# A change to a kernel

A Trainium2 kernel in Tile for eight cores. Each change is traced through the code before it is run; then its result is given, and at the end why.

## The inputs

From the reference program:

~~~python
kernel_name = 'mk_sandwich_d1_jaxref_r4_050e3d'
_drawn_inputs = setup_float32
def setup_float32(seed: int=0):
    np.random.seed(seed)
    _w = jnp.asarray
    def _L0_attn_setup():
        import jax, jax.numpy as jnp
        import numpy as np
        H = 1024
        D = H // 4
        key = jax.random.key(0)
        k1, k2, k3, k4, k5 = jax.random.split(key, 5)
        x = jax.random.normal(k1, (4, 1024, H), dtype=jnp.float32)
        s_in = 1.0 / np.sqrt(H)
        Wqkv = jax.random.normal(k2, (H, 3 * D), dtype=jnp.float32) * s_in
        bqkv = jax.random.normal(k3, (3 * D,), dtype=jnp.float32) * 0.01
        Wo = jax.random.normal(k4, (D, H), dtype=jnp.float32) * (1.0 / np.sqrt(D))
        bo = jax.random.normal(k5, (H,), dtype=jnp.float32) * 0.01
        return {'x': x, 'Wqkv': Wqkv, 'bqkv': bqkv, 'Wo': Wo, 'bo': bo}
    _L0_attn_in = _L0_attn_setup()
    def _L0_ffn_setup():
        import jax, jax.numpy as jnp
        import numpy as np
        D = 1024
        F = 2752
        B, S = (4, 512)
        key = jax.random.key(0)
        k_x, k_g, k_u, k_d = jax.random.split(key, 4)
        scale = 0.02
        return {'x': jax.random.normal(k_x, (B, S, D), dtype=jnp.float32), 'W_gate': jax.random.normal(k_g, (F, D), dtype=jnp.float32) * scale, 'W_up': jax.random.normal(k_u, (F, D), dtype=jnp.float32) * scale, 'W_down': jax.random.normal(k_d, (D, F), dtype=jnp.float32) * scale}
    _L0_ffn_in = _L0_ffn_setup()
    _d = {'L0_attn_x': _L0_attn_in['x'], 'L0_attn_Wqkv': _L0_attn_in['Wqkv'], 'L0_attn_bqkv': _L0_attn_in['bqkv'], 'L0_attn_Wo': _L0_attn_in['Wo'], 'L0_attn_bo': _L0_attn_in['bo'], 'L0_ffn_W_gate': _L0_ffn_in['W_gate'], 'L0_ffn_W_up': _L0_ffn_in['W_up'], 'L0_ffn_W_down': _L0_ffn_in['W_down']}
    _x0 = _d['L0_attn_x']
    _d['L0_attn_x'] = jax.random.normal(jax.random.fold_in(jax.random.key(0), 1), (1, 2048, 1024), dtype=_x0.dtype)
    del _x0
    return _d
def setup_float32(seed=0):
    import zlib
    import numpy as np
    out = dict(_drawn_inputs(seed))
    spreads = {}
    factors = {}
    for name, (base, spread) in spreads.items():
        noise = np.random.default_rng([zlib.crc32(name.encode()), seed]).standard_normal(out[name].shape)
        drawn = base * np.exp(spread * noise) if base else spread * noise
        out[name] = jnp.asarray(drawn.astype(out[name].dtype))
    for name, factor in factors.items():
        out[name] = (out[name] * factor).astype(out[name].dtype)
    return out
def setup_inputs():
    return {k: jnp.asarray(v).astype(jnp.bfloat16) for k, v in setup_float32(0).items()}
~~~

## The kernel

This version passes the check below.

~~~python
import contextlib
from concourse import mybir
from concourse.libnrt import get_dma_mask_from_physical, logical_to_physical_core_id
from concourse.libnrt import PhysicalAddress
from concourse.masks import make_identity
BF = mybir.dt.bfloat16
F32 = mybir.dt.float32
ACT = mybir.ActivationFunctionType
ALU = mybir.AluOpType
AX = mybir.AxisListType
CORES = ("core_a", "core_b", "hbm")
GROUP = [list(range(8))]
P = 128
NT = 22
CH = [0, 8, 14, 22]
D1 = 11
EPS = 1e-5
OUT_ENGINES = 8
def input_shard_spec():
    return {
        "L0_attn_x": (None, CORES, None),
        "L0_ffn_W_gate": (None, CORES),
        "L0_ffn_W_up": (None, CORES),
        "L0_ffn_W_down": (CORES, None),
    }
def route_to_first(arm):
    first = arm.logical - arm.logical % 8
    dst = logical_to_physical_core_id(first, arm.node_id_4 & 1, trn_type="TRN2")
    mask = get_dma_mask_from_physical(arm.pa.phys, dst)
    taken = [e for e in range(16) if mask >> e & 1][-OUT_ENGINES:]
    assert len(taken) == OUT_ENGINES
    pa = PhysicalAddress.from_phys(dst, node_id=arm.node_id_4)
    return pa, sum(1 << e for e in taken)
def kernel(tc, ins, outs):
    nc = tc.nc
    out = outs[0]
    x_in = ins["L0_attn_x"]
    wqkv_in, bqkv_in = ins["L0_attn_Wqkv"], ins["L0_attn_bqkv"]
    wo_in, bo_in = ins["L0_attn_Wo"], ins["L0_attn_bo"]
    wg_in, wu_in, wd_in = ins["L0_ffn_W_gate"], ins["L0_ffn_W_up"], ins["L0_ffn_W_down"]
    ET = mybir.EngineType
    def after(inst, earlier, why):
        tc.add_manual_dep(inst.ins, earlier.ins.name,
                          mybir.DependencyInfo(mybir.DependencyClass.Sync, mybir.DependencyReason.DATA), reason=why)
    es = contextlib.ExitStack()
    with es:
        keep = es.enter_context(tc.sbuf_pool(name="keep", bufs=1))
        natp = es.enter_context(tc.sbuf_pool(name="natp", bufs=1))
        ps_s = es.enter_context(tc.psum_pool(name="ps_s", bufs=4))
        ps_t = es.enter_context(tc.psum_pool(name="ps_t", bufs=2))
        ps_a = es.enter_context(tc.psum_pool(name="ps_a", bufs=2))
        ev_g = keep.tile([P, 8, 2752], BF, name="ev_g")
        ev_u = keep.tile([P, 8, 2752], BF, name="ev_u")
        ev_d = keep.tile([P, 8, NT, P], BF, name="ev_d")
        ev_k = keep.tile([P, 8, 2, 256], BF, name="ev_k")
        ev_v = keep.tile([P, 8, 2, 256], BF, name="ev_v")
        wt1 = keep.tile([P, 2, D1 * P], BF, name="wt1")
        wt2 = keep.tile([P, 2, D1 * P], BF, name="wt2")
        nat2 = keep.tile([P, NT * P], BF, name="nat2")
        xb = keep.tile([P, 2, 1024], BF, name="xb")
        qt = keep.tile([P, 2, 256], BF, name="qt")
        vst = keep.tile([P, 2, 256], BF, name="vst")
        bo2 = keep.tile([2, 1024], BF, name="bo2")
        bv = keep.tile([P, 256], BF, name="bv")
        bqk_b = keep.tile([P, 4], BF, name="bqk_b")
        bqk = keep.tile([P, 4], F32, name="bqk")
        ident = keep.tile([P, P], BF, name="ident")
        mhalf = keep.tile([P, 1], F32, name="mhalf")
        stats = keep.tile([P, 2, 12], F32, name="stats")
        mv = keep.tile([P, 2, 3, 2], F32, name="mv")
        rs = keep.tile([P, 2, 3, 1], F32, name="rs")
        mx = keep.tile([P, 2, 7], F32, name="mx")
        sm = keep.tile([P, 2, 8], F32, name="sm")
        hl = keep.tile([P, 2, 2], BF, name="hl")
        cv = keep.tile([P, 2, 4], F32, name="cv")
        wo = natp.tile([P, 2, 1024], BF, tag="wo", name="wo")
        nat0 = natp.tile([P, NT * P], BF, tag="n0", name="nat0")
        nat1 = natp.tile([P, NT * P], BF, tag="n1", name="nat1")
        xn = wt2[:, :, 0:1024]
        es.enter_context(tc.manual_schedule(engines={ET.PE, ET.Activation, ET.DVE, ET.Pool, ET.SP}))
        def flat(ap):
            return ap.rearrange("p a b -> p (a b)")
        def load_nat(dst, src, c, at=0):
            j0, j1 = CH[c], min(CH[c + 1], 21)
            done = nc.sync.dma_start(out=dst[:, (j0 - at) * P:(j1 - at) * P].rearrange("p (j d) -> p j d", j=j1 - j0),
                                     in_=src[0:2688, :].rearrange("(p j) d -> p j d", j=21)[:, j0:j1, :])
            if c == 2:
                nc.sync.dma_start(out=dst[0:64, (21 - at) * P:(22 - at) * P], in_=src[2688:2752, :])
            return done
        def ln_half(t, h, src, eps=None):
            nc.vector.bn_stats(stats[:, t, 6 * h:6 * h + 6], src)
            if h == 1 and eps is None:
                nc.vector.tensor_scalar_add(stats[:, t, 2:3], stats[:, t, 2:3], 1024.0 * EPS)
            elif h == 1:
                nc.vector.tensor_tensor(out=stats[:, t, 2:3], in0=stats[:, t, 2:3], in1=eps, op=ALU.add)
        def inv_sqrt(dst, src):
            nc.gpsimd.tensor_tensor(out=dst, in0=src, in1=mhalf[:], op=ALU.pow)
        def ln_finish(t, i):
            nc.vector.bn_aggr(mv[:, t, i, :], stats[:, t, :])
            inv_sqrt(rs[:, t, i, :], mv[:, t, i, 1:2])
        def transpose8(dst, src_blocks, copies, pool=ps_t, tag="pt"):
            n = len(src_blocks) // len(copies)
            pt = pool.tile([P, 8, P], BF, tag=tag, name="pt")
            for j, s in enumerate(src_blocks):
                nc.tensor.transpose(pt[:, j, :], s, ident[:])
            for i, copy in enumerate(copies):
                copy(dst[:, i * n:(i + 1) * n, :], pt[:, i * n:(i + 1) * n, :])
        coll = tc.collective(
            replica_groups=GROUP, shared_outs=[ev_k[:], ev_v[:], ev_g[:], ev_u[:], ev_d[:]], sems=12)
        def bcast(i, dst, src):
            inc = cc.remote_dma_broadcast_einops(dst, src, remote_sem=cc.sems[i], repeat="R p f -> S p R f")
            cc.wait_inc(cc.sems[i], inc, acquire=[dst])
        with tc.sbuf_pool(name="early", bufs=1) as ep:
            wqkv = ep.tile([P, 8, 768], BF, name="wqkv")
            xnT = ep.tile([P, 8, 256], BF, name="xnT")
            kst = ep.tile([P, 2, 256], BF, name="kst")
            wq_src = wqkv_in.rearrange("(k p) f -> p k f", p=P)
            def load_w(c):
                nc.sync.dma_start(out=wqkv[:, :, c * 256:(c + 1) * 256], in_=wq_src[:, :, c * 256:(c + 1) * 256])
            for t in range(2):
                for eng, hs in ((nc.sync, slice(0, 512)), (nc.scalar, slice(512, 1024))):
                    eng.dma_start(out=xb[:, t, hs], in_=x_in[0, t * P:(t + 1) * P, hs])
            load_nat(nat0, wg_in, 0)
            load_nat(nat1, wu_in, 0)
            load_w(1)
            load_w(0)
            load_w(2)
            load_nat(nat0, wg_in, 1)
            wo_load = nc.sync.dma_start(out=wo[:], in_=wo_in.rearrange("(k p) c -> p k c", p=P))
            load_nat(nat1, wu_in, 1)
            nc.scalar.dma_start(out=bqk_b[:], in_=bqkv_in[0:512].rearrange("(k p) -> p k", p=P))
            nc.scalar.dma_start(out=bv[:], in_=bqkv_in[512:768].unsqueeze(0).broadcast_to([P, 256]))
            nc.scalar.dma_start(out=bo2[:], in_=bo_in[:].unsqueeze(0).broadcast_to([2, 1024]))
            nc.vector.memset(kst[:], 0.0)
            warm = ps_s.tile([P, 512], F32, tag="s", name="warm")
            def warm_up(n):
                for i in range(n):
                    nc.tensor.matmul(warm[:], lhsT=kst[:, 0, 0:P], rhs=flat(kst[:]), start=True, stop=True)
            warm_up(9)
            make_identity(nc, ident[:])
            nc.gpsimd.memset(mhalf[:], -0.5)
            cc = coll.__enter__()
            def gu_part(slot, natt, c, copy, pool=ps_t, tag="pt", at=0):
                lo, hi = CH[c], CH[c + 1]
                for j0 in range(lo, hi, 8):
                    j1 = min(j0 + 8, hi)
                    pt = pool.tile([P, 8, P], BF, tag=tag, name="pt")
                    for j in range(j0, j1):
                        if j < 21:
                            nc.tensor.transpose(pt[:, j - j0, :], natt[:, (j - at) * P:(j - at + 1) * P], ident[:])
                        else:
                            nc.tensor.transpose(pt[:, j - j0, 0:64], natt[0:64, (j - at) * P:(j - at + 1) * P],
                                                ident[0:64, 0:64])
                    n = min(j1 * P, 2752) - j0 * P
                    done = copy(slot[:, (j0 - lo) * P:(j0 - lo) * P + n], flat(pt[:])[:, 0:n])
                return done
            def gu_send(slot, sem, ev, c):
                lo, hi = CH[c], CH[c + 1]
                w = min(hi * P, 2752) - lo * P
                bcast(sem, ev[:, :, lo * P:lo * P + w], slot[:, 0:w])
            gu_part(wt1[:, 0, :], nat0, 0, nc.scalar.copy, ps_a, "acc")
            gu_part(wt1[:, 1, :], nat1, 0, nc.scalar.copy, ps_a, "acc")
            ln_half(0, 0, xb[:, 0, 0:512])
            ln_half(0, 1, xb[:, 0, 512:1024])
            ln_half(1, 0, xb[:, 1, 0:512])
            ln_finish(0, 0)
            ln_half(1, 1, xb[:, 1, 512:1024])
            ln_finish(1, 0)
            nc.gpsimd.tensor_copy(bqk[:], bqk_b[:])
            for t in range(2):
                nc.vector.tensor_scalar(out=xn[:, t, :], in0=xb[:, t, :], scalar1=mv[:, t, 0, 0:1],
                                        scalar2=rs[:, t, 0, :], op0=ALU.subtract, op1=ALU.mult)
            for t in range(2):
                transpose8(xnT[:, :, t * P:(t + 1) * P], [xn[:, t, k * P:(k + 1) * P] for k in range(8)],
                           [nc.vector.tensor_copy])
            for t in range(2):
                kps = ps_s.tile([P, 2, P], F32, tag="s", name="kps")
                for dh in range(2):
                    for k in range(8):
                        nc.tensor.matmul(kps[:, dh, :], lhsT=wqkv[:, k, 256 + dh * P:256 + (dh + 1) * P],
                                         rhs=xnT[:, k, t * P:(t + 1) * P], start=(k == 0), stop=(k == 7))
                for dh in range(2):
                    kdone = nc.scalar.activation(kst[:, t, dh * P:(dh + 1) * P], kps[:, dh, :], ACT.Identity,
                                                 bias=bqk[:, 2 + dh:3 + dh])
                bcast(t, ev_k[:, :, t, :], kst[:, t, :])
            after(wo_load, kdone, "K first")
            for dh in range(2):
                qps = ps_s.tile([P, 256], F32, tag="s", name="qps")
                for k in range(8):
                    nc.tensor.matmul(qps[:], lhsT=wqkv[:, k, dh * P:(dh + 1) * P],
                                     rhs=xnT[:, k, :], start=(k == 0), stop=(k == 7))
                nc.scalar.activation(qt[:, dh, :], qps[:], ACT.Identity, bias=bqk[:, dh:dh + 1])
            def value_rows(t):
                vps = ps_a.tile([P, 256], F32, tag="acc", name="vps")
                for k in range(8):
                    nc.tensor.matmul(vps[:], lhsT=xnT[:, k, t * P:(t + 1) * P],
                                     rhs=wqkv[:, k, 512:768], start=(k == 0), stop=(k == 7))
                nc.vector.tensor_tensor(out=vst[:, t, :], in0=vps[:], in1=bv[:], op=ALU.add)
                bcast(2 + t, ev_v[:, :, t, :], vst[:, t, :])
            value_rows(0)
            def one_bank():
                return ps_s.tile([P, 512], F32, tag="s", name="s")
            def scores(t, i):
                s = one_bank()
                for dh in range(2):
                    nc.tensor.matmul(s[:], lhsT=qt[:, dh, t * P:(t + 1) * P],
                                     rhs=ev_k[:, 2 * i:2 * i + 2, :, dh * P:(dh + 1) * P],
                                     start=(dh == 0), stop=(dh == 1))
                return s
            def row_max(t, i, s):
                nc.vector.reduce_max(mx[:, t, i:i + 1], s[:], axis=AX.X)
                if i == 1:
                    nc.vector.tensor_scalar(out=mx[:, t, 4:5], in0=mx[:, t, 0:1], scalar1=mx[:, t, 1:2],
                                            scalar2=-1.0 / 16.0, op0=ALU.max, op1=ALU.mult)
                elif i > 1:
                    nc.vector.scalar_tensor_tensor(out=mx[:, t, 8 - i:9 - i], in0=mx[:, t, i:i + 1], scalar=-1.0 / 16.0,
                                                   in1=mx[:, t, 4:5] if i == 2 else mx[:, t, 6:7],
                                                   op0=ALU.mult, op1=ALU.min)
            sA, prA, sB, prB = [], [], [], []
            for i in range(4):
                sA.append(scores(0, i))
                row_max(0, i, sA[i])
            value_rows(1)
            gu_send(wt1[:, 0, :], 4, ev_g, 0)
            gu_send(wt1[:, 1, :], 5, ev_u, 0)
        lp = es.enter_context(tc.sbuf_pool(name="late", bufs=1, reuse_waits="tile"))
        prT = lp.tile([P, 16, P], BF, tag="prT", name="prT")
        oT = lp.tile([P, 2, P], BF, name="oT")
        denT = lp.tile([2, P], BF, name="denT")
        att = [None, None]
        x2 = [None, None]
        def exps(t, c, s):
            pr = lp.tile([P, 1024], BF, tag="pr", bufs=2, name="pr")
            for b in range(2):
                i = 2 * c + b
                nc.scalar.activation(pr[:, b * 512:(b + 1) * 512], s[i][:], ACT.Exp, bias=mx[:, t, 4 + c:5 + c],
                                     scale=1.0 / 16.0, accum_out=sm[:, t, i:i + 1])
            return pr
        def rescale(t, pr):
            nc.vector.tensor_scalar_mul(pr[:], pr[:], sm[:, t, 4:5])
        def factor(t):
            nc.scalar.activation(sm[:, t, 4:5], mx[:, t, 4:5], ACT.Exp, bias=mx[:, t, 5:6], scale=-1.0)
        def filler(n, pool=ps_t, tag="pt"):
            pt = pool.tile([P, 512], F32, tag=tag, name="filler")
            for i in range(n):
                nc.tensor.matmul(pt[:], lhsT=qt[:, 0, 0:P], rhs=flat(qt[:]), start=True, stop=True)
        def prob_T(g, pr, copies, pool=ps_t, tag="pt"):
            transpose8(prT[:, 8 * g:8 * g + 8, :], [pr[:, j * P:(j + 1) * P] for j in range(8)], copies, pool, tag)
        def denominators(t):
            den, part = sm[:, t, 5:6], sm[:, t, 7:8]
            nc.vector.tensor_tensor(out=part, in0=sm[:, t, 2:3], in1=sm[:, t, 3:4], op=ALU.add)
            nc.vector.tensor_tensor(out=den, in0=sm[:, t, 0:1], in1=sm[:, t, 1:2], op=ALU.add)
            yield
            nc.vector.scalar_tensor_tensor(out=den, in0=den, scalar=sm[:, t, 4:5], in1=part,
                                           op0=ALU.mult, op1=ALU.add)
            yield
            nc.vector.tensor_copy(hl[:, t, 0:1], den)
            nc.vector.scalar_tensor_tensor(out=sm[:, t, 6:7], in0=den, scalar=1024.0 * EPS, in1=den,
                                           op0=ALU.mult, op1=ALU.mult)
            yield
            nc.vector.tensor_tensor(out=hl[:, t, 1:2], in0=den, in1=hl[:, t, 0:1], op=ALU.subtract)
            nc.vector.tensor_scalar_mul(part, sm[:, t, 6:7], -1.0 / 1024.0)
            yield
        def den_row(t, copy, pool=ps_t, tag="pt"):
            dps = pool.tile([P, P], F32, tag=tag, name="dps")
            nc.tensor.matmul(dps[0:2, :], lhsT=hl[:, t, :], rhs=ident[:], start=True, stop=True)
            copy(denT[:], dps[0:2, :])
        def values(ops, copies, first=0, between=None):
            for dh in range(2):
                for i in range(16):
                    kb = (first + i) % 16
                    if between is not None and dh == 1 and i == 12:
                        between()
                    nc.tensor.matmul(ops[dh], lhsT=ev_v[:, kb // 2, kb % 2, dh * P:(dh + 1) * P],
                                     rhs=prT[:, kb, :], start=(i == 0), stop=(i == 15))
            for dh in range(2):
                copies[dh](oT[:, dh, :], ops[dh])
        def project(z):
            for h in range(2):
                hs = slice(h * 512, (h + 1) * 512)
                nc.tensor.matmul(z[h], lhsT=denT[:], rhs=bo2[:, hs], start=True, stop=False)
                for dh in range(2):
                    nc.tensor.matmul(z[h], lhsT=oT[:, dh, :], rhs=wo[:, dh, hs], start=False, stop=(dh == 1))
            return z
        def norm_steps(t, z):
            x2[t] = lp.tile([P, 1024], F32, name=f"x2_{t}")
            r1, mean1 = rs[:, t, 1, :], mv[:, t, 1, 0:1]
            for h in range(2):
                ln_half(t, h, z[h], eps=sm[:, t, 6:7])
                yield "moments"
            ln_finish(t, 1)
            yield "normed"
            for h in range(2):
                hs = slice(h * 512, (h + 1) * 512)
                nc.vector.scalar_tensor_tensor(out=x2[t][:, hs], in0=z[h], scalar=mean1, in1=xb[:, t, hs],
                                               op0=ALU.subtract, op1=ALU.mult, accum_out=cv[:, t, h:h + 1])
                yield "products"
            nc.vector.tensor_scalar(out=cv[:, t, 2:3], in0=cv[:, t, 0:1], scalar1=cv[:, t, 1:2],
                                    scalar2=2.0 / 1024.0, op0=ALU.add, op1=ALU.mult)
            nc.vector.tensor_scalar_add(cv[:, t, 3:4], mv[:, t, 0, 1:2], 1.0)
            yield "cov"
            nc.vector.scalar_tensor_tensor(out=cv[:, t, 2:3], in0=r1, scalar=sm[:, t, 7:8], in1=cv[:, t, 2:3],
                                           op0=ALU.mult, op1=ALU.add)
            nc.vector.scalar_tensor_tensor(out=mv[:, t, 2, 0:1], in0=mean1, scalar=r1, in1=mv[:, t, 0, 0:1],
                                           op0=ALU.mult, op1=ALU.add)
            yield "small"
            nc.vector.scalar_tensor_tensor(out=mv[:, t, 2, 1:2], in0=cv[:, t, 2:3], scalar=r1, in1=cv[:, t, 3:4],
                                           op0=ALU.mult, op1=ALU.add)
            inv_sqrt(rs[:, t, 2, :], mv[:, t, 2, 1:2])
            for h in range(2):
                hs = slice(h * 512, (h + 1) * 512)
                nc.vector.scalar_tensor_tensor(out=x2[t][:, hs], in0=z[h], scalar=r1,
                                               in1=xb[:, t, hs], op0=ALU.mult, op1=ALU.add)
                yield "residual"
            xn2 = lp.tile([P, 1024], BF, tag="pr", bufs=2, name="xn2")
            nc.vector.tensor_scalar(out=xn2[:], in0=x2[t][:], scalar1=mv[:, t, 2, 0:1],
                                    scalar2=rs[:, t, 2, :], op0=ALU.subtract, op1=ALU.mult)
            yield "applied"
            if t == 0:
                att[0] = lp.tile([P, 8, P], BF, name="xn2T0")
            else:
                att[1] = n1b[:, CH[2] * P:CH[2] * P + 1024].rearrange("p (k r) -> p k r", k=8)
            transpose8(att[t][:, :, :], [xn2[:, k * P:(k + 1) * P] for k in range(8)],
                       [nc.vector.tensor_copy, nc.scalar.copy])
            nc.vector.tensor_scalar(out=mx[:, t, 0:1], in0=mv[:, t, 1, 0:1], scalar1=rs[:, t, 1, :],
                                    scalar2=-1.0, op0=ALU.mult, op1=ALU.mult)
            yield "transposed"
            nc.scalar.activation(x2[t][:], x2[t][:], ACT.Identity, bias=mx[:, t, 0:1])
            yield "shifted"
        prA.append(exps(0, 0, sA))
        factor(0)
        prA.append(exps(0, 1, sA))
        filler(3)
        for i in range(2):
            sB.append(scores(1, i))
        rescale(0, prA[0])
        for g in range(2):
            prob_T(g, prA[g], [nc.vector.tensor_copy])
        for i in range(2, 4):
            sB.append(scores(1, i))
        den0, den1 = denominators(0), denominators(1)
        next(den0)
        row_max(1, 0, sB[0])
        next(den0)
        row_max(1, 1, sB[1])
        next(den0)
        next(den0)
        values([ps_a.tile([P, P], F32, tag="acc", name="ops")[:] for _ in range(2)],
               [nc.scalar.copy, nc.vector.tensor_copy], between=lambda: den_row(0, nc.vector.tensor_copy))
        prB.append(exps(1, 0, sB))
        row_max(1, 2, sB[2])
        zA = project([ps_t.tile([P, 512], F32, tag="pt", name="z")[:] for _ in range(2)])
        chain0, chain1 = norm_steps(0, zA), None
        row_max(1, 3, sB[3])
        factor(1)
        prB.append(exps(1, 1, sB))
        def run(chain, to):
            while next(chain, to) != to:
                pass
        run(chain0, "normed")
        def evac_later(*args):
            pending.append(args)
        pending = []
        gu_part(wt2[:, 0, :], nat0, 1, evac_later, ps_s, "s")
        prob_T(1, prB[1], [nc.scalar.copy], ps_a, "acc")
        rescale(1, prB[0])
        prob_T(0, prB[0], [nc.scalar.copy], ps_a, "acc")
        nc.scalar.copy(*pending.pop())
        gu_send(wt2[:, 0, :], 6, ev_g, 1)
        next(den1)
        run(chain0, "products")
        next(den1)
        run(chain0, "products")
        next(den1)
        run(chain0, "cov")
        next(den1)
        run(chain0, "residual")
        gu_part(wt2[:, 1, :], nat1, 1, evac_later, ps_a, "acc")
        opsB = [one_bank()[:, 0:P] for _ in range(2)]
        values(opsB, [nc.scalar.copy, nc.scalar.copy], first=8)
        nc.scalar.copy(*pending.pop())
        den_row(1, nc.scalar.copy, ps_a, "acc")
        run(chain0, "transposed")
        zB = project([one_bank()[:] for _ in range(2)])
        chain1 = norm_steps(1, zB)
        last = natp.tile([P, 2, 1024], BF, tag="wo", name="last")
        natc = [last[:, i, :] for i in range(2)]
        load_nat(natc[0], wg_in, 2, at=CH[2])
        load_nat(natc[1], wu_in, 2, at=CH[2])
        nc.sync.dma_start(out=nat2[:, 0:2752], in_=wd_in[:, :])
        gu_send(wt2[:, 1, :], 7, ev_u, 1)
        ht = natp.tile([P, NT * P], BF, tag="n0", name="ht")
        n1b = natp.tile([P, NT * P], BF, tag="n1", name="n1b")
        def hid(t, j):
            return n1b[:, j * P:(j + 1) * P] if t == 1 and j < CH[2] else ht[:, j * P:(j + 1) * P]
        def gate_up(t, jp):
            gu = ps_a.tile([P, 4, P], F32, tag="acc", name="gu")
            for q, ev in ((0, ev_g), (2, ev_u)):
                for jj in range(2):
                    j = jp + jj
                    f0 = min(j * P, 2752 - P)
                    for k in range(8):
                        nc.tensor.matmul(gu[:, q + jj, :], lhsT=ev[:, k, f0:f0 + P],
                                         rhs=att[t][:, k, :], start=(k == 0), stop=(k == 7))
            th = lp.tile([P, 2, P], F32, tag="th", bufs=2, name="th")
            src = n1b if t == 1 and jp < CH[2] else ht
            dst = src[:, jp * P:(jp + 2) * P].rearrange("p (a b) -> p a b", b=P)
            nc.scalar.activation(th[:], gu[:, 0:2, :], ACT.Tanh, scale=0.5)
            nc.vector.scalar_tensor_tensor(out=th[:], in0=th[:], scalar=1.0, in1=gu[:, 0:2, :],
                                           op0=ALU.add, op1=ALU.mult)
            nc.vector.tensor_tensor(out=dst, in0=th[:], in1=gu[:, 2:4, :], op=ALU.mult)
        def d_part(c):
            lo, hi = (0, D1) if c == 0 else (D1, NT)
            if c == 1:
                nc.vector.memset(wt2[0:64, c, 10 * P:11 * P], 0.0)
            for j0 in range(lo, hi, 8):
                j1 = min(j0 + 8, hi)
                pt = ps_t.tile([P, 8, P], BF, tag="pt", name="pt")
                for j in range(j0, j1):
                    if j < 21:
                        src = nat2[:, 0:2688].rearrange("d (p j) -> d j p", j=21)[:, j, :]
                        nc.tensor.transpose(pt[:, j - j0, :], src, ident[:])
                    else:
                        nc.tensor.transpose(pt[:, j - j0, :], nat2[:, 2624:2752], ident[:])
                full = min(j1, 21) - j0
                nc.scalar.mul(wt2[:, c, (j0 - lo) * P:(j0 - lo + full) * P], flat(pt[:, 0:full, :]), 0.5)
                if j1 == NT:
                    nc.scalar.mul(wt2[64:P, c, 10 * P:11 * P], pt[64:P, full, :], 0.5)
            bcast(10 + c, ev_d[:, :, lo:hi, :].rearrange("p r t d -> p r (t d)"), wt2[:, c, :])
        def down(t):
            y = []
            for h in range(2):
                y.append(ps_s.tile([P, 512], F32, tag="s", name="y"))
                for j in range(NT):
                    nc.tensor.matmul(y[h][:], lhsT=hid(t, j),
                                     rhs=ev_d[:, 4 * h:4 * h + 4, j, :], start=(j == 0), stop=(j == NT - 1))
                ln_half(t, h, y[h][:])
            return y
        def finish_steps(t, y):
            ln_finish(t, 0)
            zy = lp.tile([P, 1024], F32, tag="prT", name="zy")
            nc.vector.tensor_scalar_mul(mx[:, t, 1:2], mv[:, t, 0, 0:1], -1.0)
            quarters = [slice(q * 256, (q + 1) * 256) for q in range(4)]
            for qs in quarters[:2]:
                nc.vector.tensor_scalar(out=zy[:, qs], in0=y[0][:, qs], scalar1=mv[:, t, 0, 0:1], scalar2=None,
                                        op0=ALU.subtract)
            nc.scalar.activation(zy[:, 512:1024], y[1][:], ACT.Identity, bias=mx[:, t, 1:2])
            yield
            yo = lp.tile([P, 1024], BF, tag="pr", bufs=2, name="yo")
            orow = out[0].rearrange("(r t p) d -> t p r d", r=8, t=2)[t]
            for qs in quarters:
                nc.vector.scalar_tensor_tensor(out=yo[:, qs], in0=zy[:, qs], scalar=rs[:, t, 0, :],
                                               in1=x2[t][:, qs], op0=ALU.mult, op1=ALU.add)
            lands = [ev_k[:, :, 0, :], ev_k[:, :, 1, :], ev_v[:, :, 0, :], ev_v[:, :, 1, :]]
            parts = [(0, 0, 64), (0, 64, P), (1, 0, P), (2, 0, P), (3, 0, P)]
            with tc.collective(replica_groups=GROUP, shared_outs=[ev_k[:], ev_v[:]], sems=len(parts),
                               alternate_barrier_sems=True) as co:
                for arm in tc.SwitchCoreId([ET.Pool], n=256):
                    pa, mask = route_to_first(arm)
                    rank = arm.logical % 8
                    for i, (q, p0, p1) in enumerate(parts):
                        co.remote_dma(lands[q][p0:p1, rank], yo[p0:p1, quarters[q]], remote_sem=co.sems[i],
                                      pid=pa.pnc, routing_id=pa.rid, dma_engine_mask=mask)
                    if rank == 0:
                        for i, (q, p0, p1) in enumerate(parts):
                            co.wait_inc(co.sems[i], 8 * OUT_ENGINES, acquire=[lands[q][p0:p1]])
            for q, p0, p1 in parts:
                nc.sync.dma_start(out=orow[p0:p1, :, quarters[q]], in_=lands[q][p0:p1])
            yield
        def gate_up_chunk(t, c, between=()):
            between = list(between)
            for jp in range(CH[c], CH[c + 1], 2):
                gate_up(t, jp)
                if between:
                    between.pop(0)()
            for rest in between:
                rest()
        def steps(chain, n):
            def go():
                for _ in range(n):
                    next(chain, None)
            return go
        def both(a, b):
            def go():
                a()
                b()
            return go
        def third_g():
            gu_part(wt1[:, 0, :], natc[0], 2, nc.scalar.copy, at=CH[2])
            gu_send(wt1[:, 0, :], 8, ev_g, 2)
        def third_u():
            gu_part(wt1[:, 1, :], natc[1], 2, nc.scalar.copy, at=CH[2])
            gu_send(wt1[:, 1, :], 9, ev_u, 2)
        gate_up_chunk(0, 0, [steps(chain1, 2)] * 4)
        gate_up_chunk(0, 1, [steps(chain1, 2), third_g, both(steps(chain1, 1), third_u)])
        gate_up_chunk(1, 0, [both(steps(chain0, 9), steps(chain1, 9)), lambda: d_part(0), lambda: d_part(1)])
        gate_up_chunk(1, 1)
        coll.__exit__(None, None, None)
        gate_up_chunk(0, 2)
        fin0 = finish_steps(0, down(0))
        next(fin0)
        gate_up_chunk(1, 2, [steps(fin0, 1), steps(fin0, 9)])
        for _ in finish_steps(1, down(1)):
            pass
~~~

## The check

Each version is built for the chip and then run in the instruction-level simulator with its race detector on. The run must end, and the outputs must be finite and agree with the reference within bounds. A version can fail by a data race, a semaphore race, a deadlock, NaN or inf, wrong values, a read of memory that it has not written, or a refusal by the build. The simulator fills memory that was never written with NaN and refuses most reads of bytes that still belong to an earlier tile. Tile gives a tile its slot at its first write; tiles of one tag take their slots in the order in which the code first writes them, while other ready work may be reordered; a deadlock over slots is found when the kernel is built.

## Change 1, to the kernel above

~~~diff
--- before.py
+++ after.py
@@ -15,6 +15,7 @@
 CH = [0, 8, 14, 22]
 D1 = 11
 EPS = 1e-5
+STEPS = [(0, 64, 2), (64, 32, 1), (96, 32, 1)]
 OUT_ENGINES = 8
 def input_shard_spec():
     return {
@@ -59,9 +60,9 @@
         nat2 = keep.tile([P, NT * P], BF, name="nat2")
         xb = keep.tile([P, 2, 1024], BF, name="xb")
         qt = keep.tile([P, 2, 256], BF, name="qt")
-        vst = keep.tile([P, 2, 256], BF, name="vst")
+        vst = keep.tile([P, 2, 256], BF, tag="vst", name="vst")
         bo2 = keep.tile([2, 1024], BF, name="bo2")
-        bv = keep.tile([P, 256], BF, name="bv")
+        bv = keep.tile([P, 256], BF, tag="bv", name="bv")
         bqk_b = keep.tile([P, 4], BF, name="bqk_b")
         bqk = keep.tile([P, 4], F32, name="bqk")
         ident = keep.tile([P, P], BF, name="ident")
@@ -389,6 +390,15 @@
         load_nat(natc[1], wu_in, 2, at=CH[2])
         nc.sync.dma_start(out=nat2[:, 0:2752], in_=wd_in[:, :])
         gu_send(wt2[:, 1, :], 7, ev_u, 1)
+        folds = {64: keep.tile([P, P], F32, tag="bv", name="fold"), 32: None}
+        tail = keep.tile([P, P + 32], F32, tag="vst", name="tail")
+        folds[32] = tail[:, 0:P]
+        for rows, fold in folds.items():
+            same = fold[:].rearrange("p (b c) -> p b c", c=rows)
+            for g in range(P // rows):
+                ps = slice(g * rows, (g + 1) * rows)
+                nc.gpsimd.tensor_scalar_mul(same[ps], ident[ps, ps].unsqueeze(1).broadcast_to([rows, P // rows, rows]),
+                                            1.0 / 1024.0)
         ht = natp.tile([P, NT * P], BF, tag="n0", name="ht")
         n1b = natp.tile([P, NT * P], BF, tag="n1", name="n1b")
         def hid(t, j):
@@ -436,37 +446,99 @@
                                      rhs=ev_d[:, 4 * h:4 * h + 4, j, :], start=(j == 0), stop=(j == NT - 1))
                 ln_half(t, h, y[h][:])
             return y
-        def finish_steps(t, y):
-            ln_finish(t, 0)
-            zy = lp.tile([P, 1024], F32, tag="prT", name="zy")
-            nc.vector.tensor_scalar_mul(mx[:, t, 1:2], mv[:, t, 0, 0:1], -1.0)
-            quarters = [slice(q * 256, (q + 1) * 256) for q in range(4)]
-            for qs in quarters[:2]:
-                nc.vector.tensor_scalar(out=zy[:, qs], in0=y[0][:, qs], scalar1=mv[:, t, 0, 0:1], scalar2=None,
-                                        op0=ALU.subtract)
-            nc.scalar.activation(zy[:, 512:1024], y[1][:], ACT.Identity, bias=mx[:, t, 1:2])
+        lands = [ev_k[:, :, 0, :], ev_k[:, :, 1, :], ev_v[:, :, 0, :], ev_v[:, :, 1, :]]
+        lands_b = [flat(wt1[:])[:, 0:2048], flat(wt2[:])[:, 0:2048], nat2[:, 0:2048], flat(xb[:])]
+        lands_b = [land.rearrange("p (r c) -> p r c", r=8) for land in lands_b]
+        zy = lp.tile([P, 4, 256], F32, tag="prT", name="zy")
+        def to_first(co, sem, land, src):
+            for arm in tc.SwitchCoreId([ET.Pool], n=256):
+                pa, mask = route_to_first(arm)
+                rank = arm.logical % 8
+                co.remote_dma(land[:, rank], src, remote_sem=sem, pid=pa.pnc, routing_id=pa.rid, dma_engine_mask=mask)
+                if rank == 0:
+                    co.wait_inc(sem, 8 * OUT_ENGINES, acquire=[land])
+        out_coll = tc.collective(replica_groups=GROUP, shared_outs=[ev_k[:], ev_v[:], wt1[:], wt2[:], nat2[:], xb[:]],
+                                 sems=8, alternate_barrier_sems=True)
+        def finish_steps(y):
+            ln_finish(0, 0)
+            nc.vector.tensor_scalar_mul(mx[:, 0, 1:2], mv[:, 0, 0, 0:1], -1.0)
+            yield
+            for q in range(4):
+                nc.scalar.activation(zy[:, q, :], y[q // 2][:, (q % 2) * 256:(q % 2 + 1) * 256], ACT.Identity,
+                                     bias=mx[:, 0, 1:2])
             yield
             yo = lp.tile([P, 1024], BF, tag="pr", bufs=2, name="yo")
-            orow = out[0].rearrange("(r t p) d -> t p r d", r=8, t=2)[t]
-            for qs in quarters:
-                nc.vector.scalar_tensor_tensor(out=yo[:, qs], in0=zy[:, qs], scalar=rs[:, t, 0, :],
-                                               in1=x2[t][:, qs], op0=ALU.mult, op1=ALU.add)
-            lands = [ev_k[:, :, 0, :], ev_k[:, :, 1, :], ev_v[:, :, 0, :], ev_v[:, :, 1, :]]
-            parts = [(0, 0, 64), (0, 64, P), (1, 0, P), (2, 0, P), (3, 0, P)]
-            with tc.collective(replica_groups=GROUP, shared_outs=[ev_k[:], ev_v[:]], sems=len(parts),
-                               alternate_barrier_sems=True) as co:
-                for arm in tc.SwitchCoreId([ET.Pool], n=256):
-                    pa, mask = route_to_first(arm)
-                    rank = arm.logical % 8
-                    for i, (q, p0, p1) in enumerate(parts):
-                        co.remote_dma(lands[q][p0:p1, rank], yo[p0:p1, quarters[q]], remote_sem=co.sems[i],
-                                      pid=pa.pnc, routing_id=pa.rid, dma_engine_mask=mask)
-                    if rank == 0:
-                        for i, (q, p0, p1) in enumerate(parts):
-                            co.wait_inc(co.sems[i], 8 * OUT_ENGINES, acquire=[lands[q][p0:p1]])
-            for q, p0, p1 in parts:
-                nc.sync.dma_start(out=orow[p0:p1, :, quarters[q]], in_=lands[q][p0:p1])
-            yield
+            orow = out[0].rearrange("(r t p) d -> t p r d", r=8, t=2)[0]
+            for q in range(4):
+                qs = slice(q * 256, (q + 1) * 256)
+                nc.vector.scalar_tensor_tensor(out=yo[:, qs], in0=zy[:, q, :], scalar=rs[:, 0, 0, :],
+                                               in1=x2[0][:, qs], op0=ALU.mult, op1=ALU.add)
+                if q % 2:
+                    yield
+            for q in range(4):
+                to_first(co, co.sems[q], lands[q], yo[:, q * 256:(q + 1) * 256])
+            for q in range(4):
+                nc.sync.dma_start(out=orow[:, :, q * 256:(q + 1) * 256], in_=lands[q])
+            yield
+        def residual_in_steps():
+            x2s = natp.tile([P, 1024], F32, tag="wo", name="x2s")
+            for i, (r0, n, _) in enumerate(STEPS):
+                w, at = n * 8, r0 * 8
+                for g in range(P // n):
+                    nc.sync.dma_start(out=x2s[g * n:(g + 1) * n, at:at + w], in_=x2[1][r0:r0 + n, g * w:(g + 1) * w])
+            return x2s
+        def down_in_steps(x2s):
+            yo = lp.tile([P, 1024], BF, tag="pr", bufs=2, name="yo")
+            orow = out[0].rearrange("(k t r) c -> t r k c", k=8, t=2)[1]
+            sent = iter(range(4))
+            def multiply(step, y, j0, j1):
+                r0, n, _ = STEPS[step]
+                w = n * 8
+                for j in range(j0, j1):
+                    for g in range(P // n):
+                        lo = g * w // P
+                        nc.tensor.matmul(y[g * n:(g + 1) * n, 0:w], lhsT=hid(1, j)[:, r0:r0 + n],
+                                         rhs=ev_d[:, lo:lo + w // P, j, :], start=(j == 0), stop=(j == NT - 1),
+                                         tile_position=(0, g * n))
+            def moments(step, y):
+                at, w = STEPS[step][0] * 8, STEPS[step][1] * 8
+                m = tail[:, P + 8 * step:P + 8 * step + 8]
+                nc.scalar.activation(yo[:, at:at + w], y[:, 0:w], ACT.Square, accum_out=m[:, 1:2])
+                nc.vector.reduce_sum(m[:, 0:1], y[:, 0:w], axis=AX.X)
+            def norm(step, y):
+                r0, n, sends = STEPS[step]
+                at, w = r0 * 8, n * 8
+                m = tail[:, P + 8 * step:P + 8 * step + 8]
+                f = ps_t.tile([P, 2], F32, tag="pt", name="f")
+                nc.tensor.matmul(f[:], lhsT=folds[n][:], rhs=m[:, 0:2], start=True, stop=True)
+                mean, var, r = (m[:, i:i + 1] for i in (2, 3, 4))
+                nc.vector.tensor_copy(m[:, 2:4], f[:])
+                nc.vector.scalar_tensor_tensor(out=var, in0=mean, scalar=mean, in1=var, op0=ALU.mult, op1=ALU.subtract)
+                nc.vector.tensor_scalar(out=var, in0=var, scalar1=0.0, scalar2=-1.0, op0=ALU.min, op1=ALU.mult)
+                nc.gpsimd.tensor_scalar(out=r, in0=var, scalar1=EPS, scalar2=-0.5, op0=ALU.add, op1=ALU.pow)
+                z = flat(zy[:])[:, at:at + w]
+                nc.vector.tensor_scalar(out=z, in0=y[:, 0:w], scalar1=mean, scalar2=None, op0=ALU.subtract)
+                nc.vector.scalar_tensor_tensor(out=yo[:, at:at + w], in0=z, scalar=r, in1=x2s[:, at:at + w],
+                                               op0=ALU.mult, op1=ALU.add)
+                for c in range(0, w, 256):
+                    i = next(sent)
+                    to_first(co, co.sems[4 + i], lands_b[i], yo[:, at + c:at + c + 256])
+                    for g in range(P // n):
+                        eng = nc.sync if g % 2 == 0 else nc.scalar
+                        eng.dma_start(out=orow[r0:r0 + n, :, g * w + c:g * w + c + 256],
+                                      in_=lands_b[i][g * n:(g + 1) * n])
+            last = None
+            for step in range(len(STEPS)):
+                y = ps_s.tile([P, 512], F32, tag="s", name="y")
+                if last is not None:
+                    multiply(step, y, 0, 10)
+                    norm(step - 1, last)
+                    multiply(step, y, 10, NT)
+                else:
+                    multiply(step, y, 0, NT)
+                moments(step, y)
+                last = y
+            norm(len(STEPS) - 1, last)
         def gate_up_chunk(t, c, between=()):
             between = list(between)
             for jp in range(CH[c], CH[c + 1], 2):
@@ -497,8 +569,10 @@
         gate_up_chunk(1, 1)
         coll.__exit__(None, None, None)
         gate_up_chunk(0, 2)
-        fin0 = finish_steps(0, down(0))
+        x2s = residual_in_steps()
+        co = out_coll.__enter__()
+        fin0 = finish_steps(down(0))
         next(fin0)
-        gate_up_chunk(1, 2, [steps(fin0, 1), steps(fin0, 9)])
-        for _ in finish_steps(1, down(1)):
-            pass
+        gate_up_chunk(1, 2, [steps(fin0, 1), steps(fin0, 1), steps(fin0, 9)])
+        down_in_steps(x2s)
+        out_coll.__exit__(None, None, None)
~~~

### Trace

1. The diff, hunk by hunk.
 - `STEPS = [(0, 64, 2), (64, 32, 1), (96, 32, 1)]`.
 - `vst` and `bv` get tags in `keep` (bufs=1).
 - `fold` takes tag "bv", `tail` takes tag "vst"; GpSimd fills both from `ident`.
 - `finish_steps` serves t=0 only. One `zy` (tag "prT") serves both halves. `lands_b` names `wt1`, `wt2`, `nat2`, `xb` as landings. `out_coll` has 8 semaphores.
 - `residual_in_steps` fills `x2s` (tag "wo"). `down_in_steps` uses ps_s "s", ps_t "pt", `yo` (tag "pr").
 - The tail enters and leaves `out_coll` once.

2. Tags. `bv` is 256 x 2 = 512 bytes and `fold` is 128 x 4 = 512. `vst` is 1024 and `tail` is 160 x 4 = 640. `x2s` is 4096 against 4096 for `last`, and `zy` is 4096 against 4096 for `prT`. There is no growth. Are the old tiles finished by code order? `value_rows(1)` is the last use of `bv` and `vst`, before `fold`. `values(opsB, ...)` is the last read of `prT`, before `zy`. `third_u` is the last read of `last`, before `residual_in_steps()`. None of these waits points forward, so no slot cycle appears.

3. Folds. For rows=64, `same` is [P, 2, 64], and g=0,1 write partitions 0:64 and 64:128 with two copies of the diagonal block. For rows=32, four groups each write four copies. Entry (p, c) is 1/1024 where p and c agree modulo `rows`. The product with `m[:, 0:2]` therefore gives every partition the sum over its row's groups, divided by 1024. SBUF operands on GpSimd are legal, and `make_identity` wrote `ident` early.

4. `multiply`. Step 0: n=64, w=512; g=0 writes y[0:64, 0:512] from `ev_d[:, 0:4]`, g=1 writes y[64:128] from `ev_d[:, 4:8]`. Steps 1 and 2: n=32, w=256, lo=0, 2, 4, 6, at partitions 0, 32, 64, 96. Does a group's `start` clear another group's bits? The Trainium skill's PSUM page makes the cleared region the bank times the quadrants written, and groups in different quadrants are independent. The groups hold disjoint quadrants, and all use row tile 0. Each group runs j=0 to 21 with start first and stop last. `tile_position=(0, g*n)` equals the output's start partition. This closes.

5. `moments` and `norm`. ACT's Square and DVE's `reduce_sum` both read y's bank; Tile serializes two engines on one bank, so no collision follows. Columns P+8*step to P+8*step+8 end at P+24, inside P+32. m[:, 0:2] is written before the fold matmul. `var` becomes mean² − E[x²], then min with 0 and times −1, which is the variance; add EPS and pow −0.5 gives r. `f` is two columns of one ps_t bank. A VectorE instruction here has at most one PSUM tensor input. `z` uses `zy` columns 0:512, 512:768, 768:1024 after t=0 read them, which Tile orders. The Square scratch in `yo[:, at:at+w]` is overwritten by the final result in the same columns.

6. Indices. `x2s[g*n + row, at + c]` holds `x2[1][r0 + row, g*w + c]`, matching `yo`. Step 0 sends c=0 and c=256 (i=0, 1), step 1 sends i=2, step 2 sends i=3. The iterator has four entries. The output slice `[r0:r0+n, :, g*w+c : +256]` is [n, 8, 256], like `lands_b[i][g*n:(g+1)*n]`. Row order (k t r) is the former (r t p). `x2[1]` is finished by chain1's last step, run in `gate_up_chunk(1, 0, ...)`, before the copies.

7. Generator trips. The first `next(fin0)` stops after `mx`. In `gate_up_chunk(1, 2, ...)` jp runs 14, 16, 18, 20: the first hook runs the four Identity copies, the second q=0,1, and the third finishes and sends. ps_s holds two y tiles, then three more in a four-slot tag; the old ones have readers already issued.

8. Semaphores and hangs. Indices 0 to 3 serve t=0 and 4 to 7 serve t=1, each used once. Eight ranks times 8 engines is 64, and `wait_inc(sem, 8 * OUT_ENGINES, ...)` waits for 64. Can ACT hang? In `norm(step-1)` half of the output DMAs sit on ACT's queue ahead of `moments(step)`, and on rank 0 they need the landing. Other ranks reach their sends without waiting on rank 0's landings or output DMAs. No cycle arises.

9. Landing on live data. Do remote writes into `wt1`, `wt2`, `nat2`, `xb` meet local readers? Their last users (`third_u`, `d_part`, chain1's residual) precede `out_coll.__enter__()`, and all four are in `shared_outs`. Nothing printed after the entry reads their old contents.

10. What do ranks 1 to 7 hold there? Only rank 0 receives: `pa` is the first core, and the wait is under `if rank == 0`. The output DMA stands outside the switch, so every core runs `in_=lands_b[i][g * n:(g + 1) * n]`. On other ranks it reads whatever the core wrote locally. In the version before, `lands` were `ev_k` and `ev_v`, filled on every core by the broadcasts.
 - `nat2[:, 0:2048]`: the load writes 0:2752, so it is covered.
 - `xb`: all 2048 columns loaded.
 - `wt2` 0:2048: `d_part(0)` writes tiles 0 to 10 of half 0, which is 1408 columns. Half 1 to column 640 is written by `d_part(1)`. Covered.
 - `wt1` 0:2048: this is half 0 columns 0:1408 and half 1 columns 0:640. Writers of half 0: `gu_part(wt1[:, 0, :], nat0, 0, ...)` writes 8 x 128 = 1024 columns, and `third_g` with c=2 writes 2752 − 1792 = 960. Chunk 1 goes to `wt2`.
 Columns 1024:1408 of half 0 have no local writer.

11. Follow that hole. With 256 columns per rank, flat columns 1024:1280 are slot r=4 and 1280:1408 are half of slot r=5. On rank 0 the remote writes fill all eight slots. On ranks 1 to 7 `lands_b[0]` is read at i=0, by both g=0 (sync) and g=1 (scalar), over r=0 to 7. The tile is from `keep`, allocated once with its own name, so no other tile wrote those bytes. Each of those cores reads 384 never-written columns in every schedule.

12. Does the simulator object when only a DMA on another rank reads them? The bytes are NaN, and the DMA's destination is that core's `out`. The printed lines do not show whether other ranks' outputs are checked; they cannot match the reference in either version. The stated check counts a read of memory the version has not written as a failure by itself.

13. Weighing. The arithmetic, layout, PSUM groups and semaphores close. One fault stands on every schedule: the read of `wt1[:, 0, 1024:1408]` through `lands_b[0]` on ranks 1 to 7. The doubt is whether a plain DMA on those ranks is judged. The forecast is a read of never-written memory, with a NaN report as the neighbouring form.

Verdict before the run: it reads memory that it has not written, or goes out of bounds (chance of passing: 38 in 100).

### Result

The version was refused by the build.

~~~text
AssertionError: tensor_scalar on nc.gpsimd: op0=add and op1=pow must each be one of bypass, add, subtract, mult, max, min, is_equal, is_gt, is_ge, is_le, is_lt, the Pool engine's TENSOR_SCALAR op set (neuron-cc: NCC_IXCG966 "Instruction engine check failed (Pool)"; a bit-vector op pair is a Vector-engine-only form there, NCC_IBIR766). not_equal and the bit-vector ops run on nc.vector.tensor_scalar; divide, pow, mod and abs_max on neither engine's tensor_scalar
~~~

## Trying a fix

The build refuses a `tensor_scalar` on GpSimd whose second operation is `pow`: the Pool engine's set has `add` but no `pow`, and the message adds that VectorE's `tensor_scalar` has none either. The change's line in `norm`, `nc.gpsimd.tensor_scalar(out=r, in0=var, scalar1=EPS, scalar2=-0.5, op0=ALU.add, op1=ALU.pow)`, asks for exactly that pair; step 5 checked only its arithmetic. A repair must add EPS to the clamped variance and raise it to -0.5 in accepted forms. VectorE can add, and `inv_sqrt` already uses a GpSimd `tensor_tensor` with `pow` against `mhalf`, a form that the passing kernel builds. No other printed `tensor_scalar` uses `pow`. The hole of step 11, 384 columns of `wt1` without a local writer, is filled as well.

~~~diff
--- before.py
+++ after.py
@@ -139,4 +139,5 @@
                     nc.tensor.matmul(warm[:], lhsT=kst[:, 0, 0:P], rhs=flat(kst[:]), start=True, stop=True)
             warm_up(9)
+            nc.vector.memset(wt1[:, 0, 8 * P:D1 * P], 0.0)
             make_identity(nc, ident[:])
             nc.gpsimd.memset(mhalf[:], -0.5)
@@ -516,5 +517,6 @@
                 nc.vector.scalar_tensor_tensor(out=var, in0=mean, scalar=mean, in1=var, op0=ALU.mult, op1=ALU.subtract)
                 nc.vector.tensor_scalar(out=var, in0=var, scalar1=0.0, scalar2=-1.0, op0=ALU.min, op1=ALU.mult)
-                nc.gpsimd.tensor_scalar(out=r, in0=var, scalar1=EPS, scalar2=-0.5, op0=ALU.add, op1=ALU.pow)
+                nc.vector.tensor_scalar_add(var, var, EPS)
+                inv_sqrt(r, var)
                 z = flat(zy[:])[:, at:at + w]
                 nc.vector.tensor_scalar(out=z, in0=y[:, 0:w], scalar1=mean, scalar2=None, op0=ALU.subtract)
~~~

Both replacement instructions have forms that the passing kernel already builds, on [P, 1] fp32 operands, and r stays (variance + EPS) to the power -0.5. The memset touches only columns 1024:1408 of half 0, which no send or transpose copy uses, and it precedes the entry into `out_coll`. No tile grows. The risk left is in parts that the refusal hid: the tiled matmuls, the landings in reused buffers and the longer-lived collective. Chance of passing: 72 in 100.

The patched version passed the check.

The run confirms that the build accepts the addition on VectorE and the power through `inv_sqrt`, and that the rest passes the check; the patched version was not run on a chip. The patch cures the fault and gives up nothing of the change. The forecast's "no send or transpose copy uses" is too wide: `to_first` sends into those columns on rank 0. The memset was not tested alone, so its need is not proven.

## Why change 1 failed

The deciding rule belongs to the instruction form on its engine: each op of a Pool `tensor_scalar` must be in that form's own set, while the Pool `tensor_tensor` takes `pow`. The set comes from the build's message; that the Pool `tensor_tensor` takes `pow` comes from the passing kernel. Before the change every inverse square root went through `inv_sqrt`, whose exponent is the tile `mhalf`, so no `tensor_scalar` had to carry a power.

On a chip. The build refuses this version, so no program exists and nothing reaches a chip.

The trace in hindsight. Step 5 went wrong. It covered the deciding line with "add EPS and pow −0.5 gives r", checking the value and not whether GpSimd's `tensor_scalar` accepts the op. The printed code showed a warning sign: the passing kernel keeps a whole tile `mhalf` of −0.5 so that `inv_sqrt` can use `tensor_tensor`, while every vector `tensor_scalar` there uses add, subtract, mult or max. The op list itself is printed only in the message.

Steps 10 and 11 found a separate hole. Their numbers hold: the two writers of half 0 cover columns 0:1024 and 0:960 of 1408, leaving 384 unwritten. The patched version fills it, and no run shows whether it would have failed the check by itself. It was ranked first, though a build refusal comes before any read. Step 13's "One fault stands on every schedule" missed the refused line in `norm`, which decided.

Step 9's "Nothing printed after the entry reads their old contents" is false on ranks 1 to 7, where the output DMAs do so, as step 10 says.

Step 8's "waits for 64" is loose: `wait_inc` only declares the count and holds no engine; this core's later reads and writes of `land` wait. Step 10's "the wait is under `if rank == 0`" is also loose: the DMA stands after the join, and the join pads the other arms' counts to 64.

To carry over. When a change moves an operation to another instruction form, here `pow` from GpSimd's `tensor_tensor` to its `tensor_scalar`, check each op against what that engine accepts in that form; an odd constant tile such as `mhalf` is a reason to ask why the shorter form was not used.
